# A change to a kernel

A Trainium2 kernel in raw Bass. Each change is traced through the code before it is run; then its result is given, and at the end why.

## The inputs

From the reference program:

~~~python
kernel_name = 'mk_gps_d2_gnn_r16_8a53b7'
~~~

The reference program's inputs, by name, type and shape:

~~~text
x: float32 [625, 768]
src: int32 [20000]
dst: int32 [20000]
L0_gnn_W1: float32 [768, 768]
L0_gnn_b1: float32 [768]
L0_gnn_W2: float32 [768, 768]
L0_gnn_b2: float32 [768]
L0_mix_w_map: float32 [2304, 768]
L0_mix_g_k: float32 [64]
L0_mix_b_k: float32 [64]
L0_mix_g_v: float32 [64]
L0_mix_b_v: float32 [64]
L0_mix_w_out: float32 [768, 768]
L0_mix_b_out: float32 [768]
L0_ffn_gate_w: float32 [8, 768]
L0_ffn_w1: float32 [8, 768, 192]
L0_ffn_b1: float32 [8, 192]
L0_ffn_w2: float32 [8, 192, 768]
L0_ffn_b2: float32 [8, 768]
L1_gnn_W1: float32 [1024, 768]
L1_gnn_att_src1: float32 [8, 128]
L1_gnn_att_dst1: float32 [8, 128]
L1_gnn_b1: float32 [1024]
L1_gnn_W2: float32 [768, 1024]
L1_gnn_att_src2: float32 [1, 768]
L1_gnn_att_dst2: float32 [1, 768]
L1_gnn_b2: float32 [768]
L1_mix_w_qkv: float32 [768, 2304]
L1_mix_w_proj: float32 [768, 768]
L1_mix_b_proj: float32 [768]
L1_ffn_Wr: float32 [8, 768]
L1_ffn_W1: float32 [8, 3072, 768]
L1_ffn_b1: float32 [8, 3072]
L1_ffn_W2: float32 [8, 768, 3072]
L1_ffn_b2: float32 [8, 768]
L1_ffn_sW1: float32 [3072, 768]
L1_ffn_sb1: float32 [3072]
L1_ffn_sW2: float32 [768, 3072]
L1_ffn_sb2: float32 [768]
~~~

## The kernel

This version passes the check below. Parts that the changes do not touch are left out, as marked.

~~~python
# ... lines 1 to 4 stand in the diff
F32R = mybir.dt.float32r
F16 = mybir.dt.float16
BF16 = mybir.dt.bfloat16
U16 = mybir.dt.uint16
I32 = mybir.dt.int32
U32 = mybir.dt.uint32
ACT = mybir.ActivationFunctionType
ALU = mybir.AluOpType
AX_X = mybir.AxisListType.X
P = 128
T = 625
TT = (T + P - 1) // P
TP = TT * P
LAST = T - (TT - 1) * P
SIZES = [P] * (TT - 1) + [LAST]
D = 768
KD = D // P
HALF = D // 2
# ... lines 23 to 38 left out
GW = 2 * P
# ... lines 40 to 53 left out
LN_EPS = 1e-5
SLOPE = 0.2
SPANS = [(0, 320), (320, 306)]
DEPTH = 4
HOT = 7
ALL = slice(None)
class Signal:
    def __init__(self, semaphore):
        self.semaphore, self.n, self.base = semaphore, 0, 0
    def one(self):
        self.n += 1
        return self.semaphore, 1
    def dma(self):
        self.n += 16
        return self.semaphore, 16
    def now(self):
        return self.semaphore, self.n
    def mark(self):
# ... lines 72 to 77 stand in the diff
    def next(self, evicted):
        i = self.k % len(self.banks)
        self.k += 1
        if self.until[i] is not None:
            self.pe.wait_ge(*self.until[i])
        self.until[i] = evicted
        return self.banks[i]
# ... lines 85 to 87 left out
def tok(t):
    return slice(t * P, (t + 1) * P)
def at(pair, *index):
    return pair[0].__getitem__(index), pair[1].__getitem__(index)
# ... lines 92 to 94 left out
def program(nc, ins, out, slots_dram, ctx):
    pe, act, dve, pool, sp = nc.tensor, nc.scalar, nc.vector, nc.gpsimd, nc.sync
    def sb(name, shape, dt=F32, scope=None):
        return (scope or ctx).enter_context(nc.sbuf_tensor(name, shape, dt))
    def pair(name, shape, scope=None):
        return sb(name + "_hi", shape, F32R, scope), sb(name + "_lo", shape, F32R, scope)
    signals = {}
    def sig(name):
        if name not in signals:
            signals[name] = Signal(ctx.enter_context(nc.semaphore(name)))
        return signals[name]
    def sigs(*names):
        found = [sig(n) for n in names]
        for s in found:
            s.mark()
        return found
    def stage_end(*ended):
        for engine in (act, dve, pool, sp):
            for s in ended:
                engine.wait_ge(*s.now())
    psum = [ctx.enter_context(nc.psum_tensor(f"bank{i}", [P, 512], F32)) for i in range(8)]
    ring = Ring(pe, psum)
    dve_own, act_own, pool_own = sig("vector_own"), sig("scalar_own"), sig("pool_own")
    def own_step(instruction):
        instruction.then_inc(*dve_own.one())
        dve.wait_ge(*dve_own.now())
# ... lines 121 to 184 left out
    weight_read = {}
# ... lines 186 to 222 left out
    def weights_hi(i):
        for n in split_after(i):
            weight_hi(n)
    def weights_lo(i):
        e0 = place["ffn1_w1", 0, 0]
        for n in split_after(i) if i < e0 else [i + 2] if i > e0 else []:
            weight_lo(n)
# ... lines 230 to 238 left out
    def product(dst, terms, first=True, last=True):
        terms = list(terms)
        for n, (a, b) in enumerate(terms):
            end = mm3(dst, a, b, first and n == 0, last and n == len(terms) - 1)
        return end
    def product_exact_a(dst, terms):
        terms = list(terms)
# ... lines 246 to 249 left out
    def upper(p, src):
        return act.activation(p[0], src, ACT.Copy)
    def lower(p, src):
        return dve.tensor_tensor(p[1], src, p[0].bitcast(F32), ALU.subtract)
    def spread_row(src, n):
        return src.rearrange("(a n) -> a n", a=1).broadcast_to([P, n])
    ident = sb("identity", [P, P])
# ... lines 257 to 260 left out
    xT = pair("xT", [P, KD, TP])
    with ExitStack() as scope:
        count_f32 = sb("edge_terms", [P, TT * TP // 2], F32, scope)
    count = sb("edge_count", [P, TT, TP], U16)
    bias0 = sb("bias_row", [P, D])
    expert_number = sb("expert_by_load", [P, E], I32)
    stats = sb("ln_stats", [P, TT, 2, 6])
    moments = sb("ln_moments", [P, TT, 2])
    rstd = sb("ln_rstd", [P, TT])
# ... lines 270 to 291 left out
        for a0, n in parts_of_16(LAST):
# ... lines 293 to 304 left out
    def layer_norm(xn, *x_ready, scalar_meanwhile=None, vector_meanwhile=None):
        var, std, normed, turned, xT_hi, xT_lo = sigs("ln_variance", "ln_deviation", "ln_normed", "xT_turned", "xT_hi", "xT_lo")
# ... lines 307 to 329 left out
        def scalar():
# ... lines 331 to 334 left out
            for t in range(TT):
                for c in range(2):
                    act.wait_ge(*turned.at(2 * t + c + 1))
                    upper(part(t, c), banks[2 * t + c][:, 0:3 * P].rearrange("p (k n) -> p k n", k=3)).then_inc(*xT_hi.one())
        def tensor():
            pe.wait_ge(constants.semaphore, 2)
            for t in range(TT):
                pe.wait_ge(*normed.at(t + 1))
                for c in range(2):
                    bank = ring.next(xT_lo.at(2 * t + c + 1))
                    banks.append(bank)
                    for k in range(3):
                        end = pe.transpose(bank[:, k * P:(k + 1) * P], xn[:, t, (3 * c + k) * P:(3 * c + k + 1) * P], ident[:, :])
                    end.then_inc(*turned.one())
        def part(t, c):
            return at(xT, ALL, slice(3 * c, 3 * c + 3), tok(t))
        banks = []
        tensor()
# ... lines 353 to 358 stand in the diff
            if n > 0:
                sp.wait_ge(*row_added.at(TT * n))
            sp.dma_start(bias0[:, :], spread_row(ins[name], D)).then_inc(*row_in.dma())
# ... lines 362 to 368 left out
    def counting_attention():
        c0 = place["mix0_kv", 0]
# ... lines 371 to 376 left out
        scope = ExitStack()
        kv = sb("mix0_kv", [P, 2, TT, HALF], F32, scope)
        KV = 3
        with ExitStack() as lent:
            xn = sb("xn0", [P, TT, D], F32, lent)
# ... lines 382 to 463 left out
        def tensor():
# ... lines 465 to 473 left out
            def per_head(grp):
                pk, pv = (2 * grp) % KV, (2 * grp + 1) % KV
                pe.wait_ge(*kv_lo.at(2 * grp + 2))
                for pr in range(3):
                    cols = slice(pr * P, (pr + 1) * P)
# ... lines 479 to 611 left out
        def vector():
# ... lines 613 to 683 left out
            def project(i, beside):
                dve.wait_ge(*(xT_ready if i == 0 else out_added.now()))
                for c in range(2):
                    cols = slice(c * HALF, (c + 1) * HALF)
# ... lines 688 to 727 left out
        xT_ready = layer_norm(xn, x_in.now(), scalar_meanwhile=first_weights_hi, vector_meanwhile=first_weights_lo)
        for until in ring.until[3:8]:
            pe.wait_ge(*until)
        ring.banks, ring.until, ring.k = psum[0:3], ring.until[0:3], 0
# ... lines 732 to 736 left out
        ring.banks, ring.until, ring.k = psum, ring.until + [packed.now()] * 5, 0
# ... lines 738 to 740 left out
    xT_ready = counting_attention()
    def graph_convolutions(xT_ready):
        c0 = place["gnn0_w1", 0]
        (looped, adj_hi, adj_lo, deg_full, deg_root, deg_inv, h_full, h_hi, h_lo, z_full, z_relu, z_hi, z_lo, y_full, y_added, b1_in) = sigs(
            "loops_added", "adj_hi", "adj_lo", "degree_full", "degree_root", "degree_inverse", "node_full", "node_hi", "node_lo",
            "hidden_full", "hidden_acted", "hidden_hi", "hidden_lo", "sum_full", "sum_added", "hidden_bias_landed")
        scope = ExitStack()
# ... lines 748 to 751 left out
        loops = sb("counts_with_loops", [P, TT, TP], F32, scope)
        deg_row = sb("deg_row", [P, TP], F32, scope)
        deg_col = sb("deg_col", [P, TT], F32, scope)
        h_banks, deg_banks, z_banks, y_banks = [], [], [], []
        rows = ("gnn0_b2", "mix0_b")
# ... lines 757 to 763 left out
        def tensor():
            def node(layer, n):
                c, t = divmod(n, TT)
                w = weight(f"gnn0_w{layer}", c)
                bank = ring.next(h_lo.at(2 * TT * (layer - 1) + n + 1))
                h_banks.append(bank)
                product(bank[:, 0:HALF], [(at(xT, ALL, k, tok(t)), at(w, ALL, k, ALL)) for k in range(KD)]).then_inc(*h_full.one())
            pe.wait_ge(*xT_ready)
            for n in range(4):
                node(1, n)
            pe.wait_ge(*adj_lo.at(1))
            pe.wait_ge(*ones_made.now())
            for i, (a0, n) in enumerate(((0, 320), (320, 320))):
                bank = ring.next(deg_root.at(i + 1))
                deg_banks.append(bank)
                product_exact_a(bank[:, 0:n], [(ones[:, :], at(adj, ALL, k, slice(a0, a0 + n))) for k in range(TT)]).then_inc(*deg_full.one())
            for t in range(TT):
                bank = ring.next(deg_root.at(2 + t + 1))
                deg_banks.append(bank)
                for k in range(TT):
                    pe.matmul(bank[:, 0:2], adj[0][:, k, tok(t)], ones[:, 0:2], start=(k == 0), stop=False)
                    end = pe.matmul(bank[:, 0:2], adj[1][:, k, tok(t)], ones[:, 0:2], start=False, stop=(k == TT - 1))
                end.then_inc(*deg_full.one())
            for n in range(4, 2 * TT):
                node(1, n)
            pe.wait_ge(*h_lo.at(2 * TT))
            pe.wait_ge(*adj_lo.at(1 + TT))
            for m in range(KD):
                for s, (a0, n) in enumerate(SPANS):
                    bank = ring.next(z_relu.at(2 * m + s + 1))
                    z_banks.append(bank)
                    product(bank[:, 0:n], [(at(h, ALL, k, slice(m * P, (m + 1) * P)), at(adj, ALL, k, slice(a0, a0 + n)))
                                           for k in range(TT)]).then_inc(*z_full.one())
            pe.wait_ge(*z_lo.at(2 * KD))
# ... lines 798 to 809 stand in the diff
                i = 2 * TT * (layer - 1) + n
                act.wait_ge(*h_full.at(i + 1))
                upper(at(h, ALL, t, slice(c * HALF, (c + 1) * HALF)), h_banks[i][:, 0:HALF]).then_inc(*h_hi.one())
                if t == TT - 1:
                    weight_read[c0 + 2 * (layer - 1) + c] = h_full.at(i + 1)
                    weights_hi(c0 + 2 * (layer - 1) + c)
            act.wait_ge(*looped.at(TT))
            upper(at(adj, ALL, ALL, ALL), loops[:, :, :]).then_inc(*adj_hi.one())
# ... lines 818 to 820 left out
            for i, (a0, n) in enumerate(((0, 320), (320, 320))):
                act.wait_ge(*deg_full.at(i + 1))
                act.activation(deg_row[:, a0:a0 + n], deg_banks[i][:, 0:n], ACT.Sqrt).then_inc(*deg_root.one())
            for t in range(TT):
                act.wait_ge(*deg_full.at(2 + t + 1))
                act.activation(deg_col[:, t:t + 1], deg_banks[2 + t][:, 0:1], ACT.Sqrt).then_inc(*deg_root.one())
            for t in range(TT):
                act.wait_ge(*looped.at(TT + t + 1))
                upper(at(adj, ALL, t, ALL), loops[:, t, :]).then_inc(*adj_hi.one())
# ... lines 830 to 832 left out
            for m in range(KD):
                for s, (a0, n) in enumerate(SPANS):
# ... lines 835 to 839 left out
                    act.activation(tmp, z_banks[i][:, 0:n], ACT.Relu, bias=bcol[:, m:m + 1]).then_inc(*z_relu.one())
                    act.wait_ge(*z_relu.now())
# ... lines 842 to 847 stand in the diff
                i = 2 * TT * (layer - 1) + n
                dve.wait_ge(*h_hi.at(i + 1))
                lower(at(h, ALL, t, slice(c * HALF, (c + 1) * HALF)), h_banks[i][:, 0:HALF]).then_inc(*h_lo.one())
                if t == TT - 1:
                    weights_lo(c0 + 2 * (layer - 1) + c)
            dve.tensor_copy(loops[:, :, :], count[:, :, :]).then_inc(*dve_own.one())
            dve.wait_ge(*dve_own.now())
            for t in range(TT):
                dve.tensor_tensor(loops[:, t, tok(t)], loops[:, t, tok(t)], ident[:, :], ALU.add).then_inc(*looped.one())
            dve.wait_ge(*adj_hi.at(1))
            lower(at(adj, ALL, ALL, ALL), loops[:, :, :]).then_inc(*adj_lo.one())
# ... lines 859 to 862 left out
            dve.reciprocal(deg_row[:, :], deg_row[:, :]).then_inc(*dve_own.one())
            dve.wait_ge(*deg_root.at(2 + TT))
            dve.reciprocal(deg_col[:, :], deg_col[:, :]).then_inc(*dve_own.one())
            dve.wait_ge(*dve_own.now())
            for t in range(TT):
                dve.scalar_tensor_tensor(loops[:, t, :], loops[:, t, :], deg_col[:, t:t + 1], deg_row[:, :],
                                         ALU.mult, ALU.mult).then_inc(*looped.one())
                dve.wait_ge(*adj_hi.at(1 + t + 1))
                lower(at(adj, ALL, t, ALL), loops[:, t, :]).then_inc(*adj_lo.one())
                node(1, 4 + t)
            node(1, 9)
            rows_add(rows)
            for i in range(2 * KD):
                m, (a0, n) = i // 2, SPANS[i % 2]
                dve.wait_ge(*z_hi.at(i + 1))
                lower(at(xT, ALL, m, slice(a0, a0 + n)), z_tmp[:, i % 2, 0:n]).then_inc(*z_lo.one())
# ... lines 879 to 898 stand in the diff
        iota8_i = sb("expert_number_int", [P, TT, E], I32, scope)
# ... lines 900 to 902 left out
        stage_end(numbered)
# ... lines 904 to 908 left out
    def router_memory(name, scope):
        gate = sb(name + "_gate", [P, KD, E], F32, scope)
        gp = pair(name + "_gate", [P, KD, E], scope)
        gT = pair(name + "_gatesT", [E, TP], scope)
# ... lines 913 to 936 left out
    def gates_tensor(gates, banks):
        pe.wait_ge(*gates_made.at(1))
        for t in range(TT):
            bank = ring.next(gT_lo_made.at(t + 1))
            banks.append(bank)
            pe.transpose(bank[0:E, 0:P], gates[:, 0, t, :], ident[:, :]).then_inc(*gates_turned.one())
    def gates_scalar(gT, banks):
        for t in range(TT):
            act.wait_ge(*gates_turned.at(t + 1))
            upper(at(gT, ALL, tok(t)), banks[t][0:E, 0:P]).then_inc(*gT_hi_made.one())
    def gates_vector(gT, banks):
# ... lines 948 to 954 stand in the diff
            "softmax_shifted", "softmax_exp", "selector_filled", "selector_made", "hidden_bias_landed", "expert_b2_landed", "expert_b2_hi", "expert_b2_lo",
            "hidden_full", "gate_rows_full", "hidden_acted", "hidden_gated", "hidden_hi", "hidden_lo", "sum_full", "sum_added",
            "count_float", "count_turned", "count_kept", "counts_unpacked", "edges_counted")
        scope = ExitStack()
        p = sb("ffn0_p", [P, TT, E], F32, scope)
        m = sb("ffn0_m", [P, 2, TT], F32, scope)
        gate, gp, gT, best, number, hot, work, rest, gates = router_memory("ffn0", scope)
# ... lines 962 to 965 left out
        b2p = pair("ffn0_b2", [E, D], scope)
        HK = KH0 // 2
        hT_hi = sb("ffn0_hT_hi", [P, HK, TP], F32R, scope)
        with ExitStack() as whole_scope:
            acted = sb("ffn0_acted", [P, HK, TP], F32, whole_scope)
        hT = (hT_hi, sb("ffn0_hT_lo", [P, HK, TP], F32R, scope))
        logit_rows = sb("ffn0_logits_of_experts", [E, TP], F32, scope)
        count_f = sb("count_float", [P, TT, TP], F32, scope)
# ... lines 974 to 979 stand in the diff
        def sync():
# ... lines 981 to 984 left out
        def gpsimd():
            for t in range(TT):
                pool.tensor_copy(count_f[:, t, :], count[:, t, :]).then_inc(*count_f_made.one())
# ... lines 988 to 994 left out
            for t in range(TT):
# ... lines 996 to 1007 stand in the diff
                    product(bank[0:E, 0:n], [(at(gp, ALL, k, ALL), at(xT, ALL, k, slice(a0, a0 + n))) for k in range(KD)]).then_inc(*logits_full.one())
            def logits_turned():
# ... lines 1010 to 1012 left out
                for t in range(TT):
                    end = pe.transpose(bank[:, t * E:(t + 1) * E], logit_rows[:, tok(t)], ident[0:E, 0:E])
                end.then_inc(*logits_full.one())
            def counts_turned():
                pe.wait_ge(*count_f_made.at(TT))
                for t in range(TT):
                    for k0, kn in PARTS:
                        bank = ring.next(count_kept.at(len(count_banks) + 1))
                        count_banks.append(bank)
                        for k in range(kn):
                            end = pe.transpose(bank[:, k * P:(k + 1) * P], count_f[:, k0 + k, tok(t)], ident[:, :])
                        end.then_inc(*count_turned.one())
# ... lines 1025 to 1031 stand in the diff
                product(bank[:, 0:n], [(at(w, ALL, k, slice(mm * P, (mm + 1) * P)), at(xT, ALL, k, span)) for k in range(KD)]).then_inc(*hid_full.one())
            def picked(i):
                hid, _, span, n = unit(i)
                bank = ring.next(gated.at(i + 1))
# ... lines 1036 to 1046 stand in the diff
            gates_tensor(gates, gate_banks)
            hidden(6)
# ... lines 1049 to 1052 left out
            for kh in range(2):
                for i in range(max(EARLY, 12 * kh), 12 * (kh + 1)):
                    hidden(i)
# ... lines 1056 to 1072 stand in the diff
                act.wait_ge(*hid_full.at(i + 1))
                if i >= 12:
                    act.wait_ge(*y_full.at(2 * TT))
                act.activation(acted[:, k, span], hid_banks[i][:, 0:n], ACT.Gelu, bias=b1[:, hid:hid + 1]).then_inc(*gelu.one())
            def hidden_upper(i):
                _, k, span, _ = unit(i)
                act.wait_ge(*gated.at(i + 1))
                upper(at(hT, ALL, k, span), acted[:, k, span]).then_inc(*h_hi.one())
            act.wait_ge(*gate_in.at(16))
            upper(at(gp, ALL, ALL, ALL), gate[:, :, :]).then_inc(*gate_hi.one())
# ... lines 1083 to 1097 stand in the diff
            act.wait_ge(*b2_in.at(16))
            upper(at(b2p, ALL, ALL), b2[:, :]).then_inc(*b2_hi.one())
            hidden(5)
            act.wait_ge(*count_f_made.at(TT))
            for i in range(2 * TT):
                t, (k0, kn) = i // 2, PARTS[i % 2]
                act.wait_ge(*count_turned.at(i + 1))
                act.activation(count[:, t, k0 * P:(k0 + kn) * P], count_banks[i][:, 0:kn * P], ACT.Copy).then_inc(*count_kept.one())
# ... lines 1106 to 1111 left out
            for kh in range(2):
                for i in range(max(EARLY, 12 * kh), 12 * (kh + 1)):
                    hidden(i)
                    hidden_upper(i)
                    if i % 6 == 5:
# ... lines 1117 to 1125 stand in the diff
                dve.wait_ge(*gelu.at(i + 1))
                dve.wait_ge(*pick_full.at(i + 1))
                dve.tensor_tensor(acted[:, k, span], acted[:, k, span], pick_banks[i][:, 0:n], ALU.mult).then_inc(*gated.one())
                dve.wait_ge(*gated.now())
                dve.wait_ge(*h_hi.at(i + 1))
                lower(at(hT, ALL, k, span), acted[:, k, span]).then_inc(*h_lo.one())
            dve.wait_ge(*gate_hi.at(1))
            lower(at(gp, ALL, ALL, ALL), gate[:, :, :]).then_inc(*gate_lo.one())
            dve.wait_ge(*logits_kept.at(3))
            own_step(dve.tensor_reduce(m[:, 0, :], p[:, :, :], AX_X, ALU.max))
            dve.tensor_tensor(p[:, :, :], p[:, :, :], over_e(m[:, 0, :]), ALU.subtract).then_inc(*soft_low.one())
# ... lines 1137 to 1148 left out
            lower(at(b2p, ALL, ALL), b2[:, :]).then_inc(*b2_lo.one())
            gates_vector(gT, gate_banks)
            weights_lo(c0)
            dve.wait_ge(*x_ready)
            for kh in range(2):
                for i in range(12 * kh, 12 * (kh + 1)):
# ... lines 1155 to 1191 stand in the diff
            "attended_full", "attended", "attended_turned", "attended_hi", "attended_lo", "sum_full", "sum_added",
            "pads_blank", "pads_hi")
        scope = ExitStack()
        DO = DH + 1
# ... lines 1196 to 1201 left out
        WORK = 3
# ... lines 1203 to 1207 left out
        ROWS = [P] * (TT - 1) + [LAST + 1]
# ... lines 1209 to 1212 left out
        def sync():
            sp.wait_ge(*x_ready)
            sp.dma_start(bias0[:, :], spread_row(ins["mix1_b"], D)).then_inc(*row_in.dma())
            sp.dma_start(outs[:, 0, :], spread_row(ins["gat_b2"], D)).then_inc(*row_in.dma())
            weights_load(c0 + 8 + DEPTH - 1)
# ... lines 1218 to 1225 stand in the diff
            def keys(grp):
                keys_or_values(2 * grp, lambda t: elu_made.at(KEYS[grp] + t + 1))
# ... lines 1228 to 1292 left out
        def scalar():
            def elu(j, bank, wide, dst, dst_free=None):
                part = work[:, j % WORK, 0:wide]
# ... lines 1296 to 1321 left out
            def per_head(grp):
                for n in range(3 * grp, 3 * grp + 3):
                    act.wait_ge(*heads_full.at(n + 1))
                    for h in range(2):
                        blk = slice(h * DH, (h + 1) * DH)
                        cols = slice(h * DO, (h + 1) * DO)
                        upper(at(att, blk, n, cols), head_banks[n][blk, cols]).then_inc(*att_hi.one())
            def turned(t):
# ... lines 1330 to 1333 left out
                for g in range(2):
                    act.wait_ge(*o_turned.at(2 * t + g + 1))
                    upper(at(outT, ALL, t % 2, slice(3 * g, 3 * g + 3), slice(0, n)),
# ... lines 1337 to 1339 left out
                act.activation(half[:, :, :], blank, ACT.Copy).then_inc(*pads_hi.one())
            act.activation(vp[0][:, :, :, DH], ones_f[:, 0:TT * HG].rearrange("p (t h) -> p t h", t=TT), ACT.Copy).then_inc(*pads_hi.one())
# ... lines 1342 to 1347 stand in the diff
            weight_read[c0 + 1] = kv_full.at(2 * TT)
            weights_hi(c0 + 1)
            queries(0)
            per_head(0)
            weight_read[c0 + 2] = q_full.at(6)
            weights_hi(c0 + 2)
# ... lines 1354 to 1370 left out
        def vector():
            def elu(j, bank, wide, dst):
                part = work[:, j % WORK, 0:wide]
# ... lines 1374 to 1391 left out
            def per_head(grp):
                for n in range(3 * grp, 3 * grp + 3):
                    for h in range(2):
                        blk = slice(h * DH, (h + 1) * DH)
                        cols = slice(h * DO, (h + 1) * DO)
# ... lines 1397 to 1405 left out
            def attend(t):
                n = ROWS[t]
                for g in range(2):
# ... lines 1409 to 1413 left out
                    dve.tensor_tensor(outs[0:n, t % 2, g * HALF:(g + 1) * HALF].rearrange("p (h d) -> p h d", d=DH), by_head[:, :, 0:DH],
                                      inverse[0:n, g, :].unsqueeze(2).broadcast_to([n, HG, DH]), ALU.mult).then_inc(*o_ready.one())
                    dve.wait_ge(*o_ready.now())
            def turned(t):
# ... lines 1418 to 1422 left out
            def project(t, c):
                n = ROWS[t]
                cols = slice(c * HALF, (c + 1) * HALF)
                dve.wait_ge(*row_added.at(1 + TT))
                dve.wait_ge(*out_full.at(2 * t + c + 1))
                dve.tensor_tensor(x[0:n, t, cols], x[0:n, t, cols], out_banks[2 * t + c][0:n, 0:HALF], ALU.add).then_inc(*out_added.one())
# ... lines 1429 to 1434 stand in the diff
            weights_lo(c0 + 1)
            queries(0)
            per_head(0)
            weights_lo(c0 + 2)
            keys(1)
            weights_lo(c0 + 3)
# ... lines 1441 to 1448 left out
            for t in range(TT):
# ... lines 1450 to 1452 left out
                if t + 1 < TT:
                    turned(t + 1)
                if t == 2:
# ... lines 1456 to 1461 stand in the diff
        stage_end(out_added, out_full, o_full, o_lo, o_hi, row_added)
        scope.close()
# ... lines 1464 to 1470 stand in the diff
                 "att_rows_landed", "node_full", "node_hi", "node_lo", "scored", "score_turned", "score_hi", "score_lo", "rows_full", "rows_kept",
                 "edge_acted", "edge_made", "edge_exp", "edge_scaled", "ex_turned", "ex_hi", "ex_lo", "hidden_full", "hidden_acted", "hidden_hi", "hidden_lo",
                 "gat_y_full", "gat_y_added", "scored2", "h2_hi", "h2_lo", "sum_full", "sum_added")
        (x_kept, x_back, b1_in, pick_filled, pick_made, log_made, terms_made, edges_known,
         att_in, h_full, h_hi, h_lo, scored, score_turned, score_hi, score_lo, rows_full, rows_kept,
         e_acted, e_made, e_exp, e_scaled, ex_turned, ex_hi, ex_lo, z_full, z_relu, z_hi, z_lo,
         y_full, y_added, scored2, h2_hi, h2_lo, o_full, o_added) = sigs(*names)
# ... lines 1478 to 1503 left out
        free = KD * GW
# ... lines 1505 to 1508 left out
        h_banks, turn_banks, row_banks, ex_banks, z_banks, y_banks, o_banks = [], [], [], [], [], [], []
# ... lines 1510 to 1543 left out
        def sync():
            sp.dma_start(b1[:, :], ins["gat_b1"]).then_inc(*b1_in.dma())
            for grp in range(4):
                cols = slice(grp * GW, (grp + 1) * GW)
# ... lines 1548 to 1565 left out
        def gpsimd():
# ... lines 1567 to 1575 left out
            def terms(u, grp, h, t):
# ... lines 1577 to 1921 left out
        sync()
# ... lines 1923 to 1929 stand in the diff
        (xn_stored, b1_in, b1s_in, pad_made, pad_hi, pad_lo, sh_full, sh_relu, sh_hi, sh_lo, shy_full, x_added, best_apart, best_exp,
         before_filled, before_made, number_made, chosen_sum, chosen_cut, chosen_made, rank_full, rank_kept, b2_in, b2_hi, b2_lo,
         gate_b2_full, total_full, total_kept, rows_by_rank, ordered, b1_ordered, overflow_known, gates_by_load, gates_stored, slot_hot, slot_hot_used, tokens_known, gathered0, gathered1,
         r_full, r_part, r_sum, r_hi, r_lo, chunk_done, y_part, y_sum, y_turned, y_kept, rows_added0, rows_added1, row_gates_kept, out_stored) = sigs(
# ... lines 1934 to 1963 left out
        slot_bank, y_banks, yT_banks = psum[7], psum[4:8], psum[2:8]
        HALVES = [(0, TP // 2), (TP // 2, TP // 2)]
        Y_OUT = {(0, 0): (0, 1), (0, 1): (2, 3), (0, 2): (4,), (1, 0): (5,)}
        xT_ready = layer_norm(token_rows, x_ready)
        xn_ready, xn_turned = sig("ln_normed").now(), sig("xT_turned").now()
        turned, xe_hi, xe_lo = sigs("xT_turned", "xT_hi", "xT_lo")
        slot_bank_free = ring.until[7]
        ring.banks, ring.until, ring.k = psum[0:7], ring.until[0:7], 0
        scope = ExitStack()
        gate, gp, gT, best, e_number, hot, work, rest, gates = router_memory("ffn1", scope)
        logits = sb("ffn1_logits", [P, TT, E], F32, scope)
        b2p = pair("ffn1_b2", [E, D], scope)
# ... lines 1976 to 1978 left out
        before = sb("before", [P, P], F32R, scope)
# ... lines 1980 to 2112 left out
        def turn_tensor(e, j):
            r = e % 2
            n, c = divmod(j, 2)
            rows = tiles_of[e][n][1]
            pe.wait_ge(*gathered[r].at(16 * sum(len(tiles_of[i]) for i in range(r, e + 1, 2))))
            bank = ring.next(xe_lo.at(len(turn_banks) + 1))
            turn_banks.append(bank)
            for k in range(3):
                end = pe.transpose(bank[:, k * P:k * P + rows], xg[0:rows, r, n, (3 * c + k) * P:(3 * c + k + 1) * P], ident[0:rows, 0:rows])
            end.then_inc(*turned.one())
# ... lines 2123 to 2150 left out
        def routed_tensor():
            def hidden(bank, w, m, x_e, width):
                both, first = bank[:, 0:2 * width].rearrange("p (a n) -> p a n", a=2), bank[:, 0:width]
                hi, lo = at(w, ALL, ALL, slice(m * P, (m + 1) * P))
                for k in range(KD):
                    if k < KD - 1:
                        pe.matmul(both, hi[:, k, :], x_e[:, k, :, 0:width], start=(k == 0), stop=False)
                        pe.matmul(first, lo[:, k, :], x_e[:, k, 0, 0:width], start=False, stop=False)
                    else:
                        pe.matmul(first, lo[:, k, :], x_e[:, k, 0, 0:width], start=False, stop=False)
                        end = pe.matmul(both, hi[:, k, :], x_e[:, k, :, 0:width], start=False, stop=True)
                return end
# ... lines 2163 to 2173 left out
            def y_turn_tensor(e, j):
                n, half = divmod(j, 2)
                a0, rows = tiles_of[e][n]
# ... lines 2177 to 2253 left out
        def turn_scalar(e, j):
            r = e % 2
            n, c = divmod(j, 2)
            a0, rows = tiles_of[e][n]
# ... lines 2258 to 2268 left out
        def shared_scalar():
# ... lines 2270 to 2277 left out
            for c in range(NCH + 1):
                if c < NCH:
                    for m in range(3):
                        for s, (a0, n) in enumerate(SPANS):
                            i = 6 * c + 2 * m + s
                            part = hst[:, i % 2, 0:n]
# ... lines 2284 to 2304 left out
        def routed_scalar():
# ... lines 2306 to 2330 left out
            def y_turn_scalar(e, j):
                n, half = divmod(j, 2)
                rows = tiles_of[e][n][1]
# ... lines 2334 to 2376 left out
        def route_vector(step):
# ... lines 2378 to 2408 left out
            if GATE_B2 <= step < GATE_B2 + TT:
                t = step - GATE_B2
                dve.wait_ge(*x_added.now())
                for c in range(2):
                    cols = slice(c * HALF, (c + 1) * HALF)
# ... lines 2414 to 2463 left out
        def turn_vector(e, j):
            r = e % 2
            n, c = divmod(j, 2)
            a0, rows = tiles_of[e][n]
# ... lines 2468 to 2504 left out
        def routed_vector():
            def hidden_sum(e, i):
                width = CAPS[e]
                part = ht[:, i % 3, 0:width]
# ... lines 2509 to 2547 left out
        ring.banks, ring.until, ring.k = psum[0:4], ring.until[0:4], 0
# ... lines 2549 to 2593 left out
            def tensor():
                pe.wait_ge(*s_gather.at(16))
                for c in range(2):
                    for k in range(3):
                        end = pe.transpose(psum[c][:, k * P:(k + 1) * P], xg[:, 0, 0, (3 * c + k) * P:(3 * c + k + 1) * P], ident[:, :])
                    end.then_inc(*s_pe.one())
                for c in range(NCH):
                    w1 = [w_[:, 0, :].rearrange("p (k n) -> p k n", k=KD) for w_ in (whi, wlo)]
                    w2 = [w_[:, 1, :].rearrange("p (k n) -> p k n", k=3) for w_ in (whi, wlo)]
                    pe.wait_ge(*s_dve.at(4 + 5 * c + 2))
                    for m in range(3):
                        product(psum[m][:, 0:P], [(at(w1, ALL, k, slice(m * P, (m + 1) * P)), at(xT, ALL, k, slice(0, P)))
                                                  for k in range(KD)]).then_inc(*s_pe.one())
                    pe.wait_ge(*s_dve.at(4 + 5 * (c + 1)))
                    for half in range(2):
                        end = product(y_banks[half][:, 0:HALF], [(at(h_spilt, ALL, k, slice(0, P)), at(w2, ALL, k, slice(half * HALF, (half + 1) * HALF)))
                                                                 for k in range(3)], first=(c == 0), last=(c == NCH - 1))
                    end.then_inc(*s_pe.one())
# ... lines 2612 to 2722 left out
~~~

## The check

Each version is built for the chip and then run in the instruction-level simulator with its race detector on. The run must end, and the outputs must be finite and agree with the reference within bounds. A version can fail by a data race, a semaphore race, a deadlock, NaN or inf, wrong values, a read of memory that it has not written, or a refusal by the build. The simulator fills memory that was never written with NaN and refuses most reads of bytes that still belong to an earlier tile.

## Change 1, to the kernel above

~~~diff
--- before.py
+++ after.py
@@ -1,4 +1,5 @@
 from contextlib import ExitStack
+from typing import Callable, NamedTuple
 import concourse.bass as bass
 from concourse import mybir
 F32 = mybir.dt.float32
@@ -72,6 +73,15 @@
         self.base = self.n
     def at(self, n):
         return self.semaphore, self.base + n
+class TileNorm(NamedTuple):
+    stats_vector: Callable
+    root_scalar: Callable
+    scale_vector: Callable
+    turn_tensor: Callable
+    upper_scalar: Callable
+    lower_vector: Callable
+    last_tile: Callable
+    ready: list
 class Ring:
     def __init__(self, pe, banks):
         self.pe, self.banks, self.until, self.k = pe, banks, [None] * len(banks), 0
@@ -353,6 +363,52 @@
         scalar()
         vector()
         return xT_lo.now()
+    def tile_norm(memory, *xT_free):
+        var, std, normed, turned, xT_hi, xT_lo = sigs("ln_variance", "ln_deviation", "ln_normed", "xT_turned", "xT_hi", "xT_lo")
+        places = memory.rearrange("p a n -> p (a n)")[:, 0:4 * D].rearrange("p (r d) -> p r d", r=4)
+        banks = []
+        def part(t, c):
+            return at(xT, ALL, slice(3 * c, 3 * c + 3), tok(t))
+        def stats_vector(t):
+            for h in range(2):
+                dve.bn_stats(stats[:, t, h, :], x[:, t, h * HALF:(h + 1) * HALF]).then_inc(*dve_own.one())
+            dve.wait_ge(*dve_own.now())
+            own_step(dve.bn_aggr(moments[:, t, :], stats[:, t, :, :].rearrange("p a b -> p (a b)")))
+            dve.tensor_scalar(rstd[:, t:t + 1], moments[:, t, 1:2], LN_EPS, None, ALU.add).then_inc(*var.one())
+        def root_scalar(t):
+            act.wait_ge(*var.at(t + 1))
+            act.activation(rstd[:, t:t + 1], rstd[:, t:t + 1], ACT.Sqrt).then_inc(*std.one())
+        def scale_vector(t):
+            dve.wait_ge(*std.at(t + 1))
+            own_step(dve.reciprocal(rstd[:, t:t + 1], rstd[:, t:t + 1]))
+            if t >= 4:
+                dve.wait_ge(*turned.at(2 * (t - 4) + 2))
+            dve.tensor_scalar(places[:, t % 4, :], x[:, t, :], moments[:, t, 0:1], rstd[:, t:t + 1], ALU.subtract, ALU.mult).then_inc(*normed.one())
+        def turn_tensor(t):
+            pe.wait_ge(*normed.at(t + 1))
+            for c in range(2):
+                bank = ring.next(xT_lo.at(2 * t + c + 1))
+                banks.append(bank)
+                for k in range(3):
+                    end = pe.transpose(bank[:, k * P:(k + 1) * P], places[:, t % 4, (3 * c + k) * P:(3 * c + k + 1) * P], ident[:, :])
+                end.then_inc(*turned.one())
+        def upper_scalar(t):
+            if t == 0:
+                for free in xT_free:
+                    act.wait_ge(*free)
+            for c in range(2):
+                act.wait_ge(*turned.at(2 * t + c + 1))
+                upper(part(t, c), banks[2 * t + c][:, 0:3 * P].rearrange("p (k n) -> p k n", k=3)).then_inc(*xT_hi.one())
+        def lower_vector(t):
+            for c in range(2):
+                dve.wait_ge(*xT_hi.at(2 * t + c + 1))
+                lower(part(t, c), banks[2 * t + c][:, 0:3 * P].rearrange("p (k n) -> p k n", k=3)).then_inc(*xT_lo.one())
+        def last_tile():
+            upper_scalar(TT - 1)
+            lower_vector(TT - 1)
+            stage_end(turned, xT_hi, xT_lo)
+        return TileNorm(stats_vector, root_scalar, scale_vector, turn_tensor, upper_scalar, lower_vector, last_tile,
+                        [xT_lo.at(2 * t + 2) for t in range(TT)])
     row_in, row_added = sig("row_landed"), sig("row_added")
     def rows_load(names):
         for n, name in enumerate(names):
@@ -798,12 +854,14 @@
             for n in range(2 * TT):
                 node(2, n)
             pe.wait_ge(*h_lo.at(4 * TT))
-            for c in range(2):
-                for t in range(TT):
-                    bank = ring.next(y_added.at(TT * c + t + 1))
+            for t in range(TT):
+                for c in range(2):
+                    bank = ring.next(y_added.at(2 * t + c + 1))
                     y_banks.append(bank)
                     product(bank[:, 0:HALF], [(at(adj, ALL, k, tok(t)), at(h, ALL, k, slice(c * HALF, (c + 1) * HALF)))
                                               for k in range(TT)]).then_inc(*y_full.one())
+                if t > 0:
+                    norm.turn_tensor(t - 1)
         def scalar():
             def node(layer, n):
                 c, t = divmod(n, TT)
@@ -842,6 +900,10 @@
                     upper(at(xT, ALL, m, slice(a0, a0 + n)), tmp).then_inc(*z_hi.one())
             for n in range(2 * TT):
                 node(2, n)
+            for t in range(TT):
+                norm.root_scalar(t)
+                if t > 0:
+                    norm.upper_scalar(t - 1)
         def vector():
             def node(layer, n):
                 c, t = divmod(n, TT)
@@ -879,20 +941,26 @@
             for n in range(2 * TT):
                 node(2, n)
             dve.wait_ge(*row_added.now())
-            for c in range(2):
-                cols = slice(c * HALF, (c + 1) * HALF)
-                for t in range(TT):
-                    i = TT * c + t
+            for t in range(TT):
+                for c in range(2):
+                    cols = slice(c * HALF, (c + 1) * HALF)
+                    i = 2 * t + c
                     dve.wait_ge(*y_full.at(i + 1))
                     dve.tensor_tensor(x[:, t, cols], x[:, t, cols], y_banks[i][:, 0:HALF], ALU.add).then_inc(*y_added.one())
+                dve.wait_ge(*y_added.now())
+                norm.stats_vector(t)
+                norm.scale_vector(t)
+                if t > 0:
+                    norm.lower_vector(t - 1)
+        norm = tile_norm(loops[:, :, :])
         tensor()
         scalar()
         vector()
         sync()
         stage_end(y_added, y_full, h_hi)
         scope.close()
-        return y_added.now()
-    x_ready = graph_convolutions(xT_ready)
+        return y_added.now(), norm
+    x_ready, norm = graph_convolutions(xT_ready)
     iota8 = sb("expert_number", [P, TT, E])
     numbered = sig("experts_numbered")
     with ExitStack() as scope:
@@ -948,7 +1016,8 @@
         for t in range(TT):
             dve.wait_ge(*gT_hi_made.at(t + 1))
             lower(at(gT, ALL, tok(t)), banks[t][0:E, 0:P]).then_inc(*gT_lo_made.one())
-    def dense_experts(xT_ready, x_ready):
+    def dense_experts(norm, x_ready):
+        xT_ready = norm.ready
         c0 = place["ffn0_w1", 0]
         (soft_low, soft_exp, sel_filled, sel_made, b1_in, b2_in, b2_hi, b2_lo, hid_full, pick_full, gelu, gated, h_hi, h_lo, y_full, y_added,
          count_f_made, count_turned, count_kept, blanks_made, count_marked) = sigs(
@@ -974,6 +1043,7 @@
         LOGIT_SPANS = ((0, 320), (320, 320))
         ROWS = [P] * (TT - 1) + [LAST + 1]
         EARLY = 7
+        SUMS = [[(t, c) for c in range(2) for t in range(TT)], [(t, c) for t in range(TT) for c in range(2)]]
         logit_banks, gate_banks, hid_banks, pick_banks, y_banks, count_banks = [], [], [], [], [], []
         blanks = count_f[:, 0:TT // 2 + 1, :].rearrange("p t n -> p (t n)").bitcast(U16)[:, 0:TT * TP].rearrange("p (t n) -> p t n", t=TT)
         PARTS = ((0, 3), (3, 2))
@@ -996,12 +1066,13 @@
                 pool.wait_ge(*count_kept.at(2 * TT))
                 pool.tensor_scalar(blanks[:, t, :], count[:, t, :], 0.0, float(NO_EDGE), ALU.is_equal, ALU.mult).then_inc(*blanks_made.one())
         def unit(i):
-            hid = i // 2
-            a0, n = SPANS[i % 2]
+            hid = i // 6 * 3 + i % 3
+            a0, n = SPANS[i % 6 // 3]
             return hid, hid % HK, slice(a0, a0 + n), n
         def tensor():
             def logits():
                 pe.wait_ge(*gate_lo.at(1))
+                pe.wait_ge(*xT_ready[-1])
                 for s, (a0, n) in enumerate(LOGIT_SPANS):
                     bank = ring.next(logits_kept.at(s + 1))
                     logit_banks.append(bank)
@@ -1025,7 +1096,7 @@
             def hidden(i):
                 hid, _, span, n = unit(i)
                 w = weight("ffn0_w1", i // 6)
-                pe.wait_ge(*xT_ready)
+                pe.wait_ge(*xT_ready[-1 if i % 6 // 3 else (SPANS[0][1] - 1) // P])
                 bank = ring.next(gelu.at(i + 1))
                 hid_banks.append(bank)
                 mm = hid % 3
@@ -1036,11 +1107,12 @@
                 pick_banks.append(bank)
                 product_exact_a(bank[:, 0:n], [(sel[:, hid, :], at(gT, ALL, span))]).then_inc(*pick_full.one())
             hidden(0)
+            norm.turn_tensor(TT - 1)
             hidden(1)
+            hidden(2)
             logits()
-            hidden(2)
+            hidden(3)
             logits_turned()
-            hidden(3)
             hidden(4)
             hidden(5)
             counts_turned()
@@ -1056,17 +1128,19 @@
                     picked(i)
                 pe.wait_ge(*h_lo.at(12 * (kh + 1)))
                 pe.wait_ge(*b2_lo.at(1))
-                for c in range(2):
+                for i, (t, c) in enumerate(SUMS[kh]):
                     w = weight("ffn0_w2", 2 * kh + c)
                     cols = slice(c * HALF, (c + 1) * HALF)
-                    for t, n in enumerate(ROWS):
-                        rows = slice(t * P, t * P + n)
-                        bank = ring.next(y_added.at(2 * TT * kh + TT * c + t + 1))
-                        y_banks.append(bank)
-                        terms = [(at(hT, ALL, k, rows), at(w, ALL, k, ALL)) for k in range(HK)]
-                        if kh == 0:
-                            terms.append((at(gT, ALL, rows), at(b2p, ALL, cols)))
-                        product(bank[0:n, 0:HALF], terms).then_inc(*y_full.one())
+                    n = ROWS[t]
+                    rows = slice(t * P, t * P + n)
+                    bank = ring.next(y_added.at(2 * TT * kh + i + 1))
+                    y_banks.append(bank)
+                    terms = [(at(hT, ALL, k, rows), at(w, ALL, k, ALL)) for k in range(HK)]
+                    if kh == 0:
+                        terms.append((at(gT, ALL, rows), at(b2p, ALL, cols)))
+                    product(bank[0:n, 0:HALF], terms).then_inc(*y_full.one())
+                    if kh == 1 and c == 1 and t > 0:
+                        norm2.turn_tensor(t - 1)
         def scalar():
             def hidden(i):
                 hid, k, span, n = unit(i)
@@ -1083,15 +1157,15 @@
             act.wait_ge(*b1_in.at(16))
             hidden(0)
             hidden(1)
+            hidden(2)
             for s, (a0, n) in enumerate(LOGIT_SPANS):
                 act.wait_ge(*logits_full.at(s + 1))
                 act.activation(logit_rows[:, a0:a0 + n], logit_banks[s][0:E, 0:n], ACT.Copy).then_inc(*logits_kept.one())
-            hidden(2)
+            hidden(3)
             act.wait_ge(*logits_full.at(3))
             act.activation(p[:, :, :], logit_banks[2][:, 0:TT * E].rearrange("p (t e) -> p t e", e=E), ACT.Copy).then_inc(*logits_kept.one())
             act.wait_ge(*soft_low.at(1))
             act.activation(p[:, :, :], p[:, :, :], ACT.Exp).then_inc(*soft_exp.one())
-            hidden(3)
             act.wait_ge(*sel_filled.at(3))
             act.activation(sel[:, :, :], sel_f[:, :, :], ACT.Copy).then_inc(*sel_made.one())
             hidden(4)
@@ -1117,9 +1191,16 @@
                         c = i % 12 // 6
                         weight_read[c0 + 4 * kh + c] = hid_full.at(i + 1)
                         weights_hi(c0 + 4 * kh + c)
-                for c in range(2):
-                    weight_read[c0 + 4 * kh + 2 + c] = y_full.at(2 * TT * kh + TT * (c + 1))
-                    weights_hi(c0 + 4 * kh + 2 + c)
+                if kh == 0:
+                    for c in range(2):
+                        weight_read[c0 + 2 + c] = y_full.at(TT * (c + 1))
+                        weights_hi(c0 + 2 + c)
+            weight_read[c0 + 6] = weight_read[c0 + 7] = y_full.at(4 * TT)
+            weights_hi(c0 + 6)
+            for t in range(TT):
+                norm2.root_scalar(t)
+                if t > 0:
+                    norm2.upper_scalar(t - 1)
         def vector():
             def hidden(i):
                 _, k, span, n = unit(i)
@@ -1155,37 +1236,41 @@
                     hidden(i)
                     if i % 6 == 5 and i > 5:
                         weights_lo(c0 + 4 * kh + i % 12 // 6)
-                for c in range(2):
+                if kh == 0:
+                    dve.wait_ge(*blanks_made.at(TT))
+                    dve.tensor_tensor(count[:, :, :], count[:, :, :], blanks, ALU.add).then_inc(*count_marked.one())
+                else:
+                    dve.wait_ge(*y_added.at(2 * TT))
+                    dve.wait_ge(*count_marked.at(1))
+                    weights_lo(c0 + 6)
+                for j, (t, c) in enumerate(SUMS[kh]):
                     cols = slice(c * HALF, (c + 1) * HALF)
-                    if kh == 1:
-                        dve.wait_ge(*y_added.at(2 * TT))
-                    elif c == 0:
-                        dve.wait_ge(*blanks_made.at(TT))
-                        dve.tensor_tensor(count[:, :, :], count[:, :, :], blanks, ALU.add).then_inc(*count_marked.one())
-                    for t, n in enumerate(ROWS):
-                        i = 2 * TT * kh + TT * c + t
-                        dve.wait_ge(*y_full.at(i + 1))
-                        dve.tensor_tensor(x[0:n, t, cols], x[0:n, t, cols], y_banks[i][0:n, 0:HALF], ALU.add).then_inc(*y_added.one())
-                    weights_lo(c0 + 4 * kh + 2 + c)
+                    i = 2 * TT * kh + j
+                    n = ROWS[t]
+                    dve.wait_ge(*y_full.at(i + 1))
+                    dve.tensor_tensor(x[0:n, t, cols], x[0:n, t, cols], y_banks[i][0:n, 0:HALF], ALU.add).then_inc(*y_added.one())
+                    if kh == 0 and t == TT - 1:
+                        weights_lo(c0 + 2 + c)
+                    if kh == 1 and c == 1:
+                        dve.wait_ge(*y_added.now())
+                        norm2.stats_vector(t)
+                        norm2.scale_vector(t)
+                        if t > 0:
+                            norm2.lower_vector(t - 1)
+        norm2 = tile_norm(count_f[:, :, :], hid_full.at(24))
+        tensor()
+        norm.last_tile()
         gpsimd()
-        tensor()
         scalar()
         vector()
         sync()
         stage_end(y_added, y_full, h_hi, h_lo, count_marked)
         scope.close()
-        return y_added.now()
-    with ExitStack() as scope:
-        xn = sb("xn1", [P, TT, D], F32, scope)
-        xT_ready = layer_norm(xn, x_ready)
-        stage_end(sig("xT_turned"), sig("xT_hi"), sig("xT_lo"))
-    x_ready = dense_experts(xT_ready, x_ready)
-    with ExitStack() as scope:
-        xn = sb("xn2", [P, TT, D], F32, scope)
-        xT_ready = layer_norm(xn, x_ready)
-        stage_end(sig("xT_turned"), sig("xT_hi"), sig("xT_lo"))
-    def normalised_attention(xT_ready, x_ready):
+        return y_added.now(), norm2
+    x_ready, norm = dense_experts(norm, x_ready)
+    def normalised_attention(norm, x_ready):
         c0 = place["mix1_kv", 0]
+        xT_ready = norm.ready
         (kv_full, kv_hi, kv_lo, heads_full, att_hi, att_lo, q_full, elu_low, elu_exp, elu_made, elu_hi, elu_lo,
          o_full, o_ready, o_turned, o_hi, o_lo, out_full, out_added, pads_blank, pads_hi) = sigs(
             "kv_full", "kv_hi", "kv_lo", "heads_full", "att_hi", "att_lo", "q_full", "q_low", "q_exp", "q_ready", "q_hi", "q_lo",
@@ -1218,8 +1303,10 @@
         def tensor():
             def keys_or_values(n, evicted):
                 w = weight("mix1_kv", n)
-                pe.wait_ge(*xT_ready)
                 for t in range(TT):
+                    if n == 0 and t == 2:
+                        norm.turn_tensor(TT - 1)
+                    pe.wait_ge(*xT_ready[t])
                     bank = ring.next(evicted(t))
                     kv_banks.append(bank)
                     product(bank[:, 0:HALF], [(at(xT, ALL, k, tok(t)), at(w, ALL, k, ALL)) for k in range(KD)]).then_inc(*kv_full.one())
@@ -1342,6 +1429,7 @@
             act.activation(vp[1][:, :, :, DH], work[:, 0, 0:TT * HG].rearrange("p (t h) -> p t h", t=TT), ACT.Copy).then_inc(*pads_hi.one())
             act.wait_ge(*pads_hi.now())
             keys(0)
+            weights_hi(c0 - 1)
             weight_read[c0] = kv_full.at(TT)
             weights_hi(c0)
             values(0)
@@ -1429,6 +1517,7 @@
             dve.memset(work[:, :, :], 0.0).then_inc(*pads_blank.one())
             dve.wait_ge(*pads_hi.at(4))
             keys(0)
+            weights_lo(c0 - 1)
             weights_lo(c0)
             biases()
             values(0)
@@ -1456,6 +1545,7 @@
                     weights_lo(c0 + 6)
                 project(t, 1)
         tensor()
+        norm.last_tile()
         scalar()
         vector()
         sync()
@@ -1464,7 +1554,7 @@
         return out_added.now()
     row_in.mark()
     row_added.mark()
-    x_ready = normalised_attention(xT_ready, x_ready)
+    x_ready = normalised_attention(norm, x_ready)
     def graph_attention(xT_ready, x_ready):
         c0 = place["gat_w1", 0]
         names = ("tokens_stored", "x_back", "hidden_bias_landed", "selector_filled", "selector_made", "counts_read", "edge_terms_made", "edges_counted",
@@ -1923,7 +2013,7 @@
         stage_end(o_added, o_full, ex_hi, h2_hi, x_kept)
         gat.close()
         return o_added.now()
-    x_ready = graph_attention(xT_ready, x_ready)
+    x_ready = graph_attention(norm.ready[-1], x_ready)
     def sparse_experts(x_ready):
         c0 = place["ffn1_w1", "shared", 0]
         e0 = place["ffn1_w1", 0, 0]
~~~

### Trace

1. Hunks in order.
- Import: `Callable, NamedTuple`.
- `class TileNorm`: holds six per-tile emitters, `last_tile` and `ready`.
- `tile_norm`: a per-tile layer norm. It writes `stats`, `moments`, `rstd`, four places of `D` floats in a borrowed buffer, and `xT`. It counts on `ln_variance`, `ln_deviation`, `ln_normed`, `xT_turned`, `xT_hi`, `xT_lo`.
- gnn tensor: sums run t-major, index `2 * t + c`, with `norm.turn_tensor(t - 1)` for t > 0.
- gnn scalar: `root_scalar(t)`, `upper_scalar(t - 1)`.
- gnn vector: t-major adds, then stats, scale and lower. `norm = tile_norm(loops[:, :, :])` is made, and norm is returned.
- `dense_experts(norm, ...)`: `SUMS`, a new `unit`, a new order of `hidden`/`logits`, and `norm.turn_tensor(TT - 1)` after `hidden(0)`. `norm2 = tile_norm(count_f...)` precedes `tensor()` and `norm.last_tile()`.
- Both `xn1` and `xn2` norm stages are removed, together with their `stage_end` waits.
- - mix1: `xT_ready[t]`, `turn_tensor(TT - 1)` at t == 2, `last_tile`, and delayed `weights_hi` and `weights_lo` calls for `c0 - 1`.
- Graph attention takes `norm.ready[-1]`.

2. Borrowed space in the gnn. `loops` is `[P, TT, TP]` F32 with TT = 5 and TP = 640, so 3200 floats per partition. `places` takes `0:4 * D` = 3072. It fits, and the split into r = 4, d = 768 is exact.

3. Are the old contents of `loops` still needed when `places[:, 0]` is written? ACT reads them in `upper(at(adj, ALL, t, ALL), loops[:, t, :])`, and DVE waits for each read with `dve.wait_ge(*adj_hi.at(1 + t + 1))`. DVE's own last read signals `adj_lo`, which PE waits for before producing `z_full`. DVE then waits on `z_hi`, which follows from it. That chain puts the overwrite after both reads.

4. gnn tiles by hand. PE at t = 0 issues sums 0 and 1 and no turn. At t = 1 it issues sums 2 and 3, then turn 0, which waits for one `normed`. DVE at t = 0 adds both halves, waits `y_added.now()`, runs stats with `dve_own` waits, bumps `var`, and waits `std.at(1)`. ACT's `root_scalar(0)` supplies that, since its only wait is `var.at(1)`. DVE then writes place 0 and bumps `normed`.
At t = 4 DVE reuses place 0 and first waits `turned.at(2)`. Turn 0, issued by PE during t = 1, supplies both increments. ACT's `upper_scalar(3)` and DVE's `lower_vector(3)` need turn 3, which PE issues after sums 8 and 9. Those sums need no later norm. No cycle arises in this stage.

5. Does `upper_scalar(0)` overwrite `xT` while PE still reads the hidden activations there? It waits `turned.at(1)`. The transposes follow every `node(2, n)` matmul on PE, and by the Trainium skill's TensorE page matmuls start and complete in program order. The order holds even though `xT_free` is empty.

6. State of the counters when the gnn stage has been emitted. Write N, U, H, L for the values of `ln_normed`, `xT_turned`, `xT_hi`, `xT_lo` at the first `tile_norm` call. `scale_vector` ran for t = 0..4, so `normed.n` = N + 5. `turn_tensor` ran for t = 0..3, so `turned.n` = U + 8. `upper_scalar` and `lower_vector` also ran for 0..3, so `xT_hi.n` = H + 8 and `xT_lo.n` = L + 8. Tile 4 is left to the next stage.

7. Which base does tile 4 use? `sigs` does `found = [sig(n) for n in names]` and calls `s.mark()` on each. `sig` returns the cached object from `signals`. `mark` does `self.base = self.n`, and `at` returns `self.base + n` when it is called. The closures of the first norm hold these same objects. They saved no numbers, apart from the `ready` list.

8. In `dense_experts`, the line `norm2 = tile_norm(count_f[:, :, :], hid_full.at(24))` comes before `tensor()`. It marks all six signals, so the bases become N + 5, U + 8, H + 8 and L + 8. Then `tensor()` emits `hidden(0)` and `norm.turn_tensor(TT - 1)`. The first line of the latter is `pe.wait_ge(*normed.at(t + 1))` with t = 4: the wait is for N + 5 + 5 = N + 10. The intended value was N + 5.

9. Can anything raise `ln_normed` to N + 10 while PE waits? The only remaining increments are in `norm2.scale_vector(0..4)`, in the DVE branch `if kh == 1 and c == 1`. Before it DVE must pass `dve.wait_ge(*y_full.at(i + 1))`. The `y_full` increments come from PE products emitted after the stuck wait. PE waits for DVE and DVE waits for PE.

10. The other engines. `norm.last_tile()` emits `act.wait_ge(*turned.at(9))` = U + 17. PE's tile 4 would bring the semaphore only to U + 10. It also emits `dve.wait_ge(*xT_hi.at(9))` = H + 17, where ACT's two increments would give H + 10. Both engines would therefore stop even if PE passed. `hidden(0)` itself waits `xT_ready[2]`, the stored value L + 6, which is reached, so PE does arrive at the bad wait.

11. Is there an earlier failure? `scope.close()` of the gnn frees `loops` while tile 4 still sits in place 0, to be read by PE in the next stage. Later tensors may take those bytes, and `stage_end(y_added, y_full, h_hi)` does not cover that read. Lines 748 to 751 and 962 to 965, which fix the overlap, are left out. That PE read stands behind the unsatisfied wait and never executes, so it is at most a hazard behind the hang.

12. The rest, briefly. `unit(i)` maps i = 0..5 to hid 0,1,2,0,1,2 with spans 0,0,0,1,1,1. Index 23 gives hid 11, span 1, so all 24 units are covered once. `count_f` also holds 3200 floats. The `count_marked` wait precedes norm2's overwrite of `blanks`. Mix1 has no new `tile_norm` before its turn, so its bases stay as norm2 left them. The two `xn` tensors of the removed stages are no longer allocated.

13. Weighing. The wait for N + 10 on PE is fixed by printed lines and is unsatisfiable on every schedule. The reuse of freed bytes is only possible, and it lies after that wait. The gnn stage before it holds up. The forecast is a deadlock early in `dense_experts`, with PE stopped after `hidden(0)`, ACT on `xT_turned` and DVE on `xT_hi`.

Verdict before the run: it deadlocks (chance of passing: 3 in 100).

### Result

The version deadlocked.

~~~text
DeadlockException: Deadlock detected!
simulate(): machine quiescent with 9 timeline(s) still parked — deadlock:
  Core 0: DVE waits for ACT, ACT waits for PE, PE waits for DVE.
  The program has branches, so an instruction said to be still to come may never run.
  Core 0: DVE is stuck at I-5721 (TensorTensor, kernel.py:263): xT_hi (Sem149) is 18 and must be >= 27. ACT I-5717 (Activation, kernel.py:261) would add 1, but ACT is stuck at it; 49 more instructions would add to it.
  Core 0: ACT is stuck at I-5717 (Activation, kernel.py:261): xT_turned (Sem148) is 18 and must be >= 27. PE I-4590 (Matmult, kernel.py:393) would add 1, but comes 3 instructions after I-4587, where PE is stuck; 49 more instructions would add to it.
  Core 0: PE is stuck at I-4587 (EventSemaphore, just before kernel.py:393): ln_normed (Sem147) is 10 and must be >= 15. DVE I-6219 (TensorScalarPtr, kernel.py:386) would add 1, but comes 162 instructions after I-5721, where DVE is stuck; 9 more instructions would add to it.
  Core 0: SP is stuck at I-5735 (EventSemaphore, just before kernel.py:1051): xT_turned (Sem148) is 18 and must be >= 28. PE I-4590 (Matmult, kernel.py:393) would add 1, but comes 3 instructions after I-4587, where PE is stuck; 49 more instructions would add to it.
  Core 0: PL is stuck at I-5732 (EventSemaphore, just before kernel.py:1057): 
~~~

## Trying a fix

Step 8 found it: PE needs `ln_normed` 15 but has 10; ACT and DVE need 27 but have 18 (step 10). A repair can give each norm its own base and count, and reserve its full increments, which also cures SP's 28 and `norm2.ready`.

~~~diff
--- before.py
+++ after.py
@@ -365,5 +365,9 @@
         return xT_lo.now()
     def tile_norm(memory, *xT_free):
-        var, std, normed, turned, xT_hi, xT_lo = sigs("ln_variance", "ln_deviation", "ln_normed", "xT_turned", "xT_hi", "xT_lo")
+        shared = sigs("ln_variance", "ln_deviation", "ln_normed", "xT_turned", "xT_hi", "xT_lo")
+        var, std, normed, turned, xT_hi, xT_lo = counted = [Signal(s.semaphore) for s in shared]
+        for one_norm, s, total in zip(counted, shared, (TT, TT, TT, 2 * TT, 2 * TT, 2 * TT)):
+            one_norm.n = one_norm.base = s.base
+            s.n += total
         places = memory.rearrange("p a n -> p (a n)")[:, 0:4 * D].rearrange("p (r d) -> p r d", r=4)
         banks = []
~~~

Tile 4 now waits for `ln_normed` 10 and `xT_turned` 19 and 20; `norm2` starts at 20, and `last_tile` waits only for its own norm's counts. No semaphore or memory is added. The hang may have hidden a race: place 0 of the closed `loops` is read by PE while new tensors are written, and the order of `weights_lo(c0 + 6)` rests on left-out lines. A pass is still more likely than not. Chance of passing: 77 in 100.

The patched version passed the check.

The run confirms that private counts with reserved totals cure the hang; the patched version was not run on a chip. The change keeps its per-tile overlap, and no wait is added. "`norm2` starts at 20" holds for `xT_turned`, `xT_hi` and `xT_lo`; `ln_normed` starts at 10, and the starts of `ln_variance` and `ln_deviation` rest on left-out lines of `layer_norm`. The forecast's overlap and `weights_lo(c0 + 6)` risks were guesses at left-out lines, and no fault showed there.

## Why change 1 failed

By the kernel's code, `at` adds the `base` of the moment it is called, and `now` returns every increment emitted so far, also those placed behind the wait. Before the change `layer_norm` emitted all its steps before another call could `mark` the same signals. The hang guide of the Trainium skill lists unsatisfiable semaphore waits as a usual cause of hangs, so a chip would hang too (not run).

The trace in hindsight. The forecast was right, decided by step 8; step 10 holds as well.

Step 9 is false in "The only remaining increments are in `norm2.scale_vector(0..4)`". The message counts 1 + 9 = 10 remaining, five from `norm2` and likely five from the later `layer_norm` in `sparse_experts`. Those come later still, so the cycle stands.

The trace missed two faults: the count that `stage_end` takes in `last_tile`, and `norm2`'s `xT_turned`, `xT_hi` and `xT_lo` bases being 2 low.

Step 11 rested partly on left-out lines and overlooked `last_tile`, whose `turned` waits precede the dense stage's ACT, DVE, Pool and SP work emitted after it. The patched version keeps that late read and still passes.

To carry over. When closures of one stage are emitted inside a later stage, check for every `at` and `now` which `mark` and which increments have been recorded at the moment it is called, above all where a second instance over the same semaphores is made first.
